# A change to a kernel

A Trainium2 kernel in raw Bass. Each change is traced through the code before it is run; then its result is given, and at the end why.

## The inputs

From the reference program:

~~~python
kernel_name = 'mk_seq_postln_d1_jaxref_r8_6379e1'
_drawn_inputs = setup_inputs
def setup_inputs(seed: int=0):
    np.random.seed(seed)
    _w = jnp.asarray
    def _L0_attn_setup():
        import jax, jax.numpy as jnp
        import numpy as np
        B, S, D_MODEL = (4, 256, 128)
        NUM_HEADS, HEAD_DIM = (16, 64)
        EPS = 1e-06
        key = jax.random.key(seed)
        ks = jax.random.split(key, 6)
        hd = NUM_HEADS * HEAD_DIM
        scale_in = 1.0 / np.sqrt(D_MODEL)
        scale_hd = 1.0 / np.sqrt(hd)
        return {'x': jax.random.normal(ks[0], (B, S, D_MODEL), dtype=jnp.float32), 'w_q': jax.random.normal(ks[1], (D_MODEL, hd), dtype=jnp.float32) * scale_in, 'w_k': jax.random.normal(ks[2], (D_MODEL, hd), dtype=jnp.float32) * scale_in, 'w_v': jax.random.normal(ks[3], (D_MODEL, hd), dtype=jnp.float32) * scale_in, 'w_proj': jax.random.normal(ks[4], (hd, D_MODEL), dtype=jnp.float32) * scale_hd, 'b_proj': jax.random.normal(ks[5], (D_MODEL,), dtype=jnp.float32) * 0.01, 'ln_gamma': jnp.ones((D_MODEL,), dtype=jnp.float32), 'ln_beta': jnp.zeros((D_MODEL,), dtype=jnp.float32)}
    _L0_attn_in = _L0_attn_setup()
    def _L0_ffn_setup():
        import jax, jax.numpy as jnp
        import numpy as np
        DIM = 128
        HIDDEN = 384
        SCALE = 1.0 / 127.0
        def _dequant(w_int, dtype):
            return w_int.astype(dtype) * jnp.asarray(SCALE, dtype)
        key = jax.random.key(seed)
        k_x, k_g, k_u, k_d = jax.random.split(key, 4)
        x = jax.random.normal(k_x, (4, 256, DIM), dtype=jnp.float32)
        w_gate = jax.random.randint(k_g, (HIDDEN, DIM), -127, 128, dtype=jnp.int32)
        w_up = jax.random.randint(k_u, (HIDDEN, DIM), -127, 128, dtype=jnp.int32)
        w_down = jax.random.randint(k_d, (DIM, HIDDEN), -127, 128, dtype=jnp.int32)
        return {'x': x, 'w_gate': w_gate, 'w_up': w_up, 'w_down': w_down}
    _L0_ffn_in = _L0_ffn_setup()
    _d = {'L0_attn_x': _L0_attn_in['x'], 'L0_attn_w_q': _L0_attn_in['w_q'], 'L0_attn_w_k': _L0_attn_in['w_k'], 'L0_attn_w_v': _L0_attn_in['w_v'], 'L0_attn_w_proj': _L0_attn_in['w_proj'], 'L0_attn_b_proj': _L0_attn_in['b_proj'], 'L0_attn_ln_gamma': _L0_attn_in['ln_gamma'], 'L0_attn_ln_beta': _L0_attn_in['ln_beta'], 'L0_ffn_w_gate': _L0_ffn_in['w_gate'], 'L0_ffn_w_up': _L0_ffn_in['w_up'], 'L0_ffn_w_down': _L0_ffn_in['w_down']}
    _x0 = _d['L0_attn_x']
    _d['L0_attn_x'] = jax.random.normal(jax.random.fold_in(jax.random.key(seed), 1), (4, 1024, 128), dtype=_x0.dtype)
    del _x0
    return _d
def setup_inputs(seed=0):
    import zlib
    import numpy as np
    out = dict(_drawn_inputs(seed))
    spreads = {'L0_attn_ln_gamma': (1.0, 0.2), 'L0_attn_ln_beta': (0.0, 0.1)}
    factors = {'L0_attn_b_proj': 6.191}
    for name, (base, spread) in spreads.items():
        noise = np.random.default_rng([zlib.crc32(name.encode()), seed]).standard_normal(out[name].shape)
        drawn = base * np.exp(spread * noise) if base else spread * noise
        out[name] = jnp.asarray(drawn.astype(out[name].dtype))
    for name, factor in factors.items():
        out[name] = (out[name] * factor).astype(out[name].dtype)
    return out
~~~

## The kernel

This version passes the check below. Parts that the changes do not touch are left out, as marked.

~~~python
from contextlib import ExitStack
import concourse.bass as bass
from concourse import mybir
F32 = mybir.dt.float32
F16 = mybir.dt.float16
I32 = mybir.dt.int32
ALU = mybir.AluOpType
ACT = mybir.ActivationFunctionType
AX_X = mybir.AxisListType.X
ROWS = (slice(0, 64), slice(64, 128))
def attention_ffn_program(nc, x, w_q, w_k, w_v, w_proj, b_proj, ln_gamma, ln_beta, w_gate, w_up, w_down, out):
    B, S, D = x.shape
    HD = w_q.shape[1]
    HIDDEN = w_gate.shape[0]
    DH = 64
    T = B * S
    TILES = T // 128
    KT = S // 128
    PB = HD // 128
    PAIRS = B * PB
    HB = HIDDEN // 128
    GROUP = 512
    GT = GROUP // 128
    GROUPS = T // GROUP
    RING = 4
    W_SCALE = 64.0
    Q_SCALE = DH ** -0.5 / W_SCALE
    MAXJ = 2 * KT * 2
    assert D == 128 and S == 1024 and DH * 2 == 128 and PB == 8
    with ExitStack() as ctx:
        def sb(name, shape, dt):
            return ctx.enter_context(nc.sbuf_tensor(name, shape, dt))
        def sem(name):
            return ctx.enter_context(nc.semaphore(name))
        x_tok = sb("x_tok", [128, T], F32)
        y_tok = sb("y_tok", [128, T], F32)
        x_split = sb("x_split", [128, B, 2, S], F16)
        w_split = sb("w_split", [128, PB, 6, 128], F16)
        wp_all = sb("wp_all", [128, PB, D], F32)
        x_slot = sb("x_slot", [128, 2, S], F16)
        w_slot = [sb(f"w_slot{s}", [128, 6, 128], F16) for s in range(2)]
        wp_slot = [sb(f"wp_slot{s}", [128, D], F32) for s in range(2)]
        q_hh = [[sb(f"q_hh{s}{h}", [128, S], F16) for h in range(2)] for s in range(2)]
        q_lm = [[sb(f"q_lm{s}{h}", [128, S], F16) for h in range(2)] for s in range(2)]
        k_hl = [[sb(f"k_hl{s}{h}", [128, S], F16) for h in range(2)] for s in range(2)]
        k_h1 = [[sb(f"k_h1{s}{h}", [128, S], F16) for h in range(2)] for s in range(2)]
        v_slot = [sb(f"v_slot{s}", [128, KT, 128], F32) for s in range(2)]
        probs = sb("probs", [128, RING, 2, S], F32)
        prob_sum = [sb(f"prob_sum{s}", [128, 2, S], F32) for s in range(2)]
        o_raw = [sb(f"o_raw{s}", [128, S], F32) for s in range(2)]
        o_norm = sb("o_norm", [128, S], F32)
        row_sum = sb("row_sum", [128, S], F32)
        row_inv = sb("row_inv", [128, S], F32)
        tile_max = sb("tile_max", [128, MAXJ // 2, 2], F32)
        max16 = sb("max16", [128, MAXJ // 2], F16)
        max_rows = sb("max_rows", [MAXJ // 2, 128], F16)
        ident = sb("ident", [128, 128], F32)
        neg_ident = sb("neg_ident", [128, 128], F16)
        ones64 = sb("ones64", [128, 64], F32)
        b_all = sb("b_all", [128, D], F32)
        gamma_all = sb("gamma_all", [128, D], F32)
        beta_all = sb("beta_all", [128, D], F32)
        wg_t = sb("wg_t", [128, HB, 128], F32)
        wu_t = sb("wu_t", [128, HB, 128], F32)
        wd_t = sb("wd_t", [128, HB, 128], F32)
        stage = probs[:, :, :, :].rearrange("p r h n -> p (r h n)")
        w_stage = [stage[:, k * HD:(k + 1) * HD] for k in range(3)]
        ffn_int = [stage[:, 3 * HD + k * HIDDEN:3 * HD + (k + 1) * HIDDEN].bitcast(I32) for k in range(3)]
        ffn_f = [stage[:, 3 * HD + (3 + k) * HIDDEN:3 * HD + (4 + k) * HIDDEN] for k in range(3)]
        sil = stage[:, 0:HB * GROUP]
        h_buf = [stage[:, (1 + s) * HB * GROUP:(2 + s) * HB * GROUP] for s in range(2)]
# ... lines 72 to 82 left out
        EPS = (1e-6, 1e-5, 1e-5)
        eps_tile = [sb(f"eps_tile{k}", [128, GT], F32) for k in range(3)]
        ps = ctx.enter_context(nc.psum_tensor("ps", [128, 4096], F32))
# ... lines 86 to 89 left out
        side = ps[:, 5 * 512:7 * 512]
# ... lines 91 to 123 left out
        v_kept = sem("v_kept")
        max_scores = sem("max_scores")
        row_max = sem("row_max")
        m_joined = sem("m_joined")
        m_turned = sem("m_turned")
        m_rows = sem("m_rows")
        scores = sem("scores")
        exped = sem("exped")
        weighed = sem("weighed")
        summed = sem("summed")
        o_kept = sem("o_kept")
        summed_late = sem("summed_late")
        sum_spread = sem("sum_spread")
        sum_kept = sem("sum_kept")
        inverted = sem("inverted")
        o_normed = sem("o_normed")
        projected = sem("projected")
        y_added = sem("y_added")
        end_normed = sem("end_normed")
        end_projected = sem("end_projected")
        end_added = sem("end_added")
        norm_parts = [sem(f"norm_parts{k}") for k in range(3)]
        parts_seen = sem("parts_seen")
        norm_stats = [sem(f"norm_stats{k}") for k in range(3)]
        eps_added = [sem(f"eps_added{k}") for k in range(3)]
# ... lines 149 to 164 left out
        NSUM = 2 * (KT - 1)
        LAST = PAIRS - 1
        POINTS = (0, 1, "values 0", 2, 3, "values 1")
        MAX_TILES = {(2, 0): [2], (2, 2): [2], (2, 3): [2], (2, 5): [2],
# ... lines 169 to 173 left out
        MAX_BANKS = [b for at in sorted(MAX_TILES) for b in MAX_TILES[at]]
        assert len(MAX_BANKS) == MAXJ
        V_AT = (1, 5)
        SPREAD_AT = (2, 2)
        O_AT = (4, 3)
        O_TILES = sum(len(MAX_TILES[at]) for at in MAX_TILES if at <= O_AT)
        TURN_AT = (7, 5)
        LAST_O_AT = (7, 4)
        AFTER_SPREAD = next(c for c in range(MAXJ) if MAX_BANKS[c] < 2)
        BEFORE_O = max(c for c in range(O_TILES) if MAX_BANKS[c] < 2)
        AFTER_O = next(c for c in range(O_TILES, MAXJ) if MAX_BANKS[c] < 2)
        NSC = 4 * KT
        LAST_USE = [max(k for k in range(NSC) if k % 3 == b) for b in range(3)]
        block = ctx.enter_context(nc.Block())
        class Pair:
            def __init__(self, eng, i, off):
                self.eng, self.i, self.off, self.kept = eng, i, off, {}
            def times(self, n, more=0):
                if isinstance(self.i, int):
                    return (2 * self.i + self.off) * n + more
                if n not in self.kept:
                    self.kept[n] = self.eng.snap(self.i * (2 * n))
                return self.kept[n] + (self.off * n + more)
            def second(self, n, more=0):
                if isinstance(self.i, int):
                    return (2 * self.i + self.off) // 2 * n + more
                key = ("half", n)
                if key not in self.kept:
                    self.kept[key] = self.eng.snap(self.i * n)
                return self.kept[key] + (self.off // 2 * n + more)
            def batch(self, n, more=0):
                if isinstance(self.i, int):
                    return (2 * self.i + self.off) // PB * n + more
                return self.eng.snap((self.i + self.off // 2) // (PB // 2) * n + more)
            def step(self, by):
                other = Pair(self.eng, self.i, self.off + by)
                other.kept = self.kept
                return other
            def batch_cols(self):
                if isinstance(self.i, int):
                    b = (2 * self.i + self.off) // PB
                    return slice(b * S, (b + 1) * S)
                return bass.ds(self.eng.snap((self.i + self.off // 2) // (PB // 2) * S), S)
            def cols(self):
                if isinstance(self.i, int):
                    g = 2 * self.i + self.off
                    return slice(g * GROUP, (g + 1) * GROUP)
                return bass.ds(self.times(GROUP), GROUP)
            @property
            def number(self):
                return 2 * self.i + self.off if isinstance(self.i, int) else None
            @property
            def begin(self):
                return isinstance(self.i, int) and 2 * self.i + self.off < 1
            @property
            def early(self):
                return isinstance(self.i, int) and 2 * self.i + self.off < 2
            @property
            def parity(self):
                return self.off % 2
        def over_pairs(eng, pair, last_pair):
            for k in range(3):
                pair(Pair(eng, k // 2, k % 2), k, False)
            with eng.Fori(1, (PAIRS - 2) // 2) as i:
                kept = {}
                for off in (1, 2):
                    this = Pair(eng, i, off)
                    this.kept = kept
                    pair(this, 2, False)
            last_pair(Pair(eng, LAST // 2, LAST % 2))
        def alone(eng, step, number):
            step(Pair(eng, 0, number), lambda k: 0 <= number + k < GROUPS)
        def over_groups(eng, step):
            for number in range(2):
                alone(eng, step, number)
            with eng.Fori(1, GROUPS // 2 - 1) as i:
                kept = {}
                for off in range(2):
                    g = Pair(eng, i, off)
                    g.kept = kept
                    step(g, lambda k: True)
            for number in range(GROUPS - 2, GROUPS + 1):
                alone(eng, step, number)
        def split_tiles(a):
            return a.rearrange("p (t d) -> p t d", d=D)
# ... lines 259 to 313 left out
        def _(pool):
            for k, m in enumerate((ident, neg_ident)):
                pool.memset(m[:, :], 0.0).then_inc(made, 1)
                pool.wait_ge(made, 2 * k + 1)
                pool.affine_select(out=m[:, :], in_=m[:, :], compare_op=ALU.not_equal, fill=-1.0 if k else 1.0,
                                   base=0, pattern=[[-1, 128]], channel_multiplier=1).then_inc(made, 1)
            pool.memset(ones64[:, :], 1.0).then_inc(consts, 1)
            pool.memset(minus_half[:, :], -0.5).then_inc(consts, 1)
            pool.memset(zeros[:, :], 0.0).then_inc(consts, 1)
# ... lines 323 to 336 left out
            def norm_o(r, first):
                pool.wait_ge(inverted, r.times(KT, KT))
                pool.wait_ge(o_kept, r.times(1, 1))
                if not first:
                    pool.wait_ge(projected, r.times(1))
                pool.tensor_tensor(o_norm[:, :], o_raw[r.parity][:, :], row_inv[:, :], ALU.mult)\
                    .then_inc(o_normed, 1)
            def pair(p, behind, last):
                tot = prob_sum[p.parity]
                for kt in range(1, KT):
                    for h in range(1 if last else 2):
                        pool.wait_ge(exped, p.times(NSC, 4 * kt + 2 * h + 2))
                        if kt == 1 and behind == 2:
                            pool.wait_ge(sum_spread, p.times(1, -1))
                        if kt == 1:
                            a = probs[:, 0, h, :]
                        else:
                            pool.wait_ge(summed, p.times(NSUM, kt - 1 if last else 2 * (kt - 2) + h + 1))
                            a = tot[:, h, :]
                        pool.tensor_tensor(tot[:, h, :], a, probs[:, kt % RING, h, :], ALU.add).then_inc(summed, 1)
                    if kt == 2 and behind == 2:
                        norm_o(p.step(-2), False)
                    if kt == 3 and last:
                        alone(pool, group, -2)
                    if kt == 5 and last:
                        norm_o(p.step(-1), False)
                if last:
                    alone(pool, group, -1)
# ... lines 365 to 380 left out
            def add_x(g):
                s = g.parity
                pool.wait_ge(t_ready, g.times(1, 1))
                tiles = split_tiles(t_buf[s])
                pool.tensor_tensor(tiles, tiles, gamma_all[:, :].unsqueeze(1).to_broadcast([128, GT, D]), ALU.mult)\
                    .then_inc(gamma_done, 1)
                pool.wait_ge(gamma_done, g.times(1, 1))
                pool.tensor_tensor(r1_buf[s], t_buf[s], x_tok[:, g.cols()], ALU.add).then_inc(r1_ready, 1)
            def group(g, has):
                if has(1):
                    rstd_of(g.step(1), 1, False)
                if has(2):
                    rstd_of(g.step(2), 0, True)
                    add_x(g.step(2))
                if has(-1):
                    rstd_of(g.step(-1), 2, True)
# ... lines 397 to 400 left out
        def _(act):
# ... lines 402 to 412 left out
            for k in range(3):
                act.activation(w_split[:, :, 2 * k, :], w_stage[k].rearrange("p (j n) -> p j n", n=128),
                               ACT.Copy, scale=W_SCALE).then_inc(w_high, 1)
            for b in range(B):
                act.wait_ge(x_turned, b + 1)
                act.activation(x_split[:, b, 0, :], ps[:, b * S:(b + 1) * S], ACT.Copy).then_inc(x_high, 1)
            for k, w_t in enumerate((wg_t, wu_t, wd_t)):
                act.wait_ge(ffn_turned, k + 1)
                act.activation(w_t[:, :, :], ps[:, k * 512:k * 512 + HIDDEN].rearrange("p (j n) -> p j n", n=128),
                               ACT.Copy).then_inc(ffn_kept, 1)
            def keep_q(n):
                act.wait_ge(q_proj, n.times(1, 1))
                for h in range(2):
                    act.activation(q_hh[n.parity][h][ROWS[h], :], side[ROWS[h], :], ACT.Copy, scale=Q_SCALE)\
                       .then_inc(q_high, 1)
            def keep_k(n, h):
                act.wait_ge(k_proj, n.times(1, 1))
                act.activation(k_h1[n.parity][h][ROWS[h], :], side[ROWS[h], :], ACT.Copy, scale=1 / W_SCALE)\
                   .then_inc(k_high, 1)
            def keep_v(n):
                act.wait_ge(v_proj, n.times(1, 1))
                act.activation(v_slot[n.parity][:, :, :], side.rearrange("p (t n) -> p t n", n=128), ACT.Copy,
                               scale=1 / W_SCALE).then_inc(v_kept, 1)
            def keep_max_rows(n, first=False):
                act.wait_ge(m_turned, n.times(1, 1))
                if not first:
                    before = n.step(-1)
                    act.wait_ge(m_here[before.parity], before.second(32, 32))
                act.activation(max_rows[:, :], side_bank[2][0:MAXJ // 2, 0:128], ACT.Copy).then_inc(m_rows, 1)
            def exp(p, kt, j, first, last):
                h, c = j // 2, j % 2
                act.wait_ge(scores, p.times(NSC, 4 * kt + j + 1))
                if c == 0 and (kt >= RING or not first):
                    act.wait_ge(weighed, p.times(KT, kt - RING + 1))
                if c == 0 and kt < RING and not first:
                    act.wait_ge(summed, p.times(NSUM, 2 * (kt - RING) + h + 1))
                elif c == 0 and kt >= RING and not last:
                    act.wait_ge(summed, p.times(NSUM, 2 * max(kt - RING - 1, 0) + h + 1))
                elif c == 0 and kt >= RING:
                    act.wait_ge((summed, summed_late)[h], (1 - h) * LAST * NSUM + max(kt - RING, 1))
                act.activation(probs[:, kt % RING, h, c * 512:(c + 1) * 512], score_bank[(4 * kt + j) % 3], ACT.Exp)\
                   .then_inc(exped, 1)
            def keep_o(q, first):
                act.wait_ge(weighed, q.times(KT, KT))
                if not first:
                    act.wait_ge(o_normed, q.times(1, -1))
                act.activation(o_raw[q.parity][:, :], o_ps, ACT.Copy).then_inc(o_kept, 1)
            def keep_sum(q, first):
                act.wait_ge(sum_spread, q.times(1, 1))
                if not first:
                    act.wait_ge(inverted, q.times(KT))
                act.activation(row_sum[:, :], side, ACT.Copy).then_inc(sum_kept, 1)
            start = Pair(act, 0, 0)
            keep_q(start)
            keep_k(start, 0)
            keep_k(start, 1)
            keep_v(start)
            keep_max_rows(start, True)
            def pair(p, behind, last):
                n, q = p.step(1), p.step(-1)
                first = behind == 0
                if not last:
                    keep_q(n)
                for kt in range(KT):
                    for j in range(4):
                        if kt == 1 and j < 2 and not last:
                            keep_k(n, j)
                        if kt == 2 and j == 2 and behind:
                            keep_sum(q, behind == 1)
                        exp(p, kt, j, first, last)
                    if kt == 0 and behind:
                        keep_o(q, behind == 1)
                    if kt == 1 and not last:
                        keep_v(n)
                    if kt == 4 and last:
                        alone(act, group, -2)
                if not last:
                    keep_max_rows(n)
            def apply(g, k, dst, src, done):
                s = g.parity
                act.wait_ge(shift_done[k], g.times(1, 1))
                for t in range(GT):
                    last = act.activation(dst[:, t, :], src[:, t, :], ACT.Identity, bias=shift[k][s][:, t:t + 1],
                                          scale=rstd[k][s][:, t:t + 1])
                last.then_inc(done, 1)
            def first_norm(g):
                if not g.early:
                    act.wait_ge(r1_ready, g.times(1, -1))
                apply(g, 0, split_tiles(t_buf[g.parity]), split_tiles(y_tok[:, g.cols()]), t_ready)
            def third_norm(g):
                s = g.parity
                act.wait_ge(out_free[s], g.second(16, 16))
                apply(g, 2, split_tiles(out_buf[s]), split_tiles(r2_buf[s]), out_ready)
            def turn_kept(g):
                act.wait_ge(x1_turned, g.times(1, 1))
                act.activation(x1_t[g.parity], turn_ps, ACT.Copy).then_inc(x1_t_kept, 1)
            def silu(g, j):
                act.wait_ge(gated, g.times(HB, j + 1))
                if not g.begin:
                    act.wait_ge(h_ready, g.times(HB, j + 1 - HB))
                act.activation(sil[:, j * GROUP:(j + 1) * GROUP], gate_ps[j], ACT.Silu).then_inc(silu_done, 1)
            def group(g, has):
                if has(0):
                    silu(g, 0)
                if has(2):
                    first_norm(g.step(2))
                if has(0):
                    silu(g, 1)
                if has(1):
                    turn_kept(g.step(1))
                if has(0):
                    silu(g, 2)
                if has(-1):
                    third_norm(g.step(-1))
            over_pairs(act, pair, lambda p: pair(p, 2, True))
            end = Pair(act, LAST // 2, LAST % 2)
            alone(act, group, -1)
            keep_o(end, False)
            keep_sum(end, False)
            over_groups(act, group)
        @block.tensor
        def _(pe):
            pe.wait_ge(made, 4)
            for b in range(B):
                pe.wait_ge(x_loaded[b], 16)
                for t in range(b * KT, (b + 1) * KT):
                    mm = pe.transpose(ps[:, t * 128:(t + 1) * 128], x_tok[:, t * D:(t + 1) * D], ident[:, :])
                mm.then_inc(x_turned, 1)
            pe.wait_ge(x_high, B)
            pe.wait_ge(x_low, B)
            pe.wait_ge(ffn_cast, 3)
            for k in range(3):
                for j in range(HB):
                    mm = pe.transpose(ps[:, k * 512 + j * 128:k * 512 + (j + 1) * 128],
                                      ffn_f[k][:, j * 128:(j + 1) * 128], ident[:, :])
                mm.then_inc(ffn_turned, 1)
            def project(n, k, done):
                w = w_slot[n.parity]
                for t, (wp, xp) in enumerate(((2 * k, 1), (2 * k + 1, 0), (2 * k, 0))):
                    for c in range(2):
                        mm = pe.matmul(side_bank[c], w[:, wp, :], x_slot[:, xp, c * 512:(c + 1) * 512],
                                       start=t == 0, stop=t == 2)
                mm.then_inc(done, 1)
            def project_q(n):
                pe.wait_ge(w_here[n.parity], n.second(16, 16))
                pe.wait_ge(x_here, n.batch(16, 16))
                project(n, 0, q_proj)
            def project_k(n):
                pe.wait_ge(q_high, n.times(2, 2))
                pe.wait_ge(q_low, n.times(2, 2))
                project(n, 1, k_proj)
            def project_v(n):
                pe.wait_ge(k_high, n.times(2, 2))
                pe.wait_ge(k_low, n.times(2, 2))
                w = w_slot[n.parity]
                for t in range(KT):
                    for i, (wp, xp) in enumerate(((4, 1), (5, 0), (4, 0))):
                        mm = pe.matmul(side[:, t * 128:(t + 1) * 128], x_slot[:, xp, t * 128:(t + 1) * 128],
                                       w[:, wp, :], start=i == 0, stop=i == 2)
                mm.then_inc(v_proj, 1)
            def max_tile(n, c, first=False):
                h, qt, half = c // (2 * KT), c // 2 % KT, c % 2
                if MAX_BANKS.index(2) == c and not first:
                    pe.wait_ge(m_rows, n.times(1))
                if c == 0:
                    pe.wait_ge(q_twin, n.times(2, 2))
                    pe.wait_ge(k_twin, n.times(2, 2))
                if MAX_BANKS[c] in MAX_BANKS[:c]:
                    pe.wait_ge(row_max, n.times(MAXJ, c - MAX_BANKS[:c][::-1].index(MAX_BANKS[c])))
                pe.matmul(side_bank[MAX_BANKS[c]], q_hh[n.parity][h][:, qt * 128:(qt + 1) * 128],
                          k_hl[n.parity][h][:, half * 512:(half + 1) * 512], start=True, stop=True)\
                  .then_inc(max_scores, 1)
            def turn_max(n):
                pe.wait_ge(m_joined, n.times(1, 1))
                pe.matmul(side_bank[2][0:MAXJ // 2, 0:128], max16[:, :], neg_ident[:, :], start=True, stop=True)\
                  .then_inc(m_turned, 1)
            def score_high(p, kt, j, first):
                k, h, c = 4 * kt + j, j // 2, j % 2
                if k >= 3:
                    pe.wait_ge(exped, p.times(NSC, k - 2))
                elif not first:
                    pe.wait_ge(exped, p.times(NSC, LAST_USE[k] + 1 - NSC))
                s = p.parity
                pe.matmul(score_bank[k % 3], k_hl[s][h][:, kt * 128:(kt + 1) * 128],
                          q_hh[s][h][:, c * 512:(c + 1) * 512], start=True, stop=False)
            def score_low(p, kt, j):
                k, h, c = 4 * kt + j, j // 2, j % 2
                s = p.parity
                if k == 0:
                    pe.wait_ge(m_here[s], p.second(32, 32))
                pe.matmul(score_bank[k % 3], k_h1[s][h][:, kt * 128:(kt + 1) * 128],
                          q_lm[s][h][:, c * 512:(c + 1) * 512], start=False, stop=True).then_inc(scores, 1)
            def weigh(p, kt, c, first):
                pe.wait_ge(exped, p.times(NSC, 4 * kt + c + 3))
                if kt == 0 and c == 0:
                    pe.wait_ge(v_kept, p.times(1, 1))
                    if not first:
                        pe.wait_ge(o_kept, p.times(1))
                for h in range(2):
                    mm = pe.matmul(o_ps[ROWS[h], c * 512:(c + 1) * 512], v_slot[p.parity][:, kt, ROWS[h]],
                                   probs[:, kt % RING, h, c * 512:(c + 1) * 512],
                                   start=kt == 0, stop=kt == KT - 1)
                if c == 1:
                    mm.then_inc(weighed, 1)
            def spread_sum(q, last=False):
                if last:
                    pe.wait_ge(summed, LAST * NSUM + KT - 1)
                    pe.wait_ge(summed_late, KT - 1)
                else:
                    pe.wait_ge(summed, q.times(NSUM, NSUM))
                for c in range(2):
                    for h in range(2):
                        mm = pe.matmul(side[ROWS[h], c * 512:(c + 1) * 512], ones64[:, :],
                                       prob_sum[q.parity][:, h, c * 512:(c + 1) * 512], start=True, stop=True)
                mm.then_inc(sum_spread, 1)
            def project_o(q):
                pe.wait_ge(o_normed, q.times(1, 1))
                pe.wait_ge(wp_here[q.parity], q.second(16, 16))
                for t in range(KT):
                    mm = pe.matmul(side[:, t * D:(t + 1) * D], o_norm[:, t * 128:(t + 1) * 128],
                                   wp_slot[q.parity][:, :], start=True, stop=True)
                mm.then_inc(projected, 1)
            start = Pair(pe, 0, 0)
            pe.wait_ge(ffn_kept, 3)
            project_q(start)
            project_k(start)
            project_v(start)
            pe.wait_ge(v_kept, 1)
            for c in range(MAXJ):
                max_tile(start, c, True)
            turn_max(start)
            pe.wait_ge(padded, 8)
            pe.wait_ge(consts, 1)
            pe.wait_ge(q_low, 2)
            def pair(p, behind, last):
                n, q, r = p.step(1), p.step(-1), p.step(-2)
                first = behind == 0
                for j in (2, 0, 1):
                    score_high(p, 0, j, first)
                if not last:
                    project_q(n)
                if behind:
                    weigh(q, KT - 1, 0, behind == 1)
                for j in range(3):
                    score_low(p, 0, j)
                if behind:
                    weigh(q, KT - 1, 1, behind == 1)
                score_high(p, 0, 3, first)
                score_low(p, 0, 3)
                if not last:
                    project_k(n)
                c = 0
                for kt in range(1, KT):
                    for point, work in enumerate(POINTS):
                        at = (kt, point)
                        if work in range(4):
                            score_high(p, kt, work, first)
                            score_low(p, kt, work)
                        else:
                            weigh(p, kt - 1, int(work[-1]), first)
                        for _ in () if last else MAX_TILES.get(at, ()):
                            if behind and c == AFTER_SPREAD:
                                pe.wait_ge(sum_kept, q.times(1, 1))
                            if not behind and c == AFTER_SPREAD:
                                pe.wait_ge(v_kept, n.times(1, 1))
                            if behind == 2 and c == AFTER_O:
                                pe.wait_ge(y_added, r.times(1, 1))
                            max_tile(n, c)
                            c += 1
                        if at == V_AT and not last:
                            project_v(n)
                        if at == SPREAD_AT and behind:
                            if not last:
                                pe.wait_ge(v_kept, n.times(1, 1))
                            spread_sum(q)
                        if at == O_AT and behind == 2:
                            if last:
                                pe.wait_ge(sum_kept, q.times(1, 1))
                            else:
                                pe.wait_ge(row_max, n.times(MAXJ, BEFORE_O + 1))
                            project_o(r)
                        if at == LAST_O_AT and last:
                            pe.wait_ge(y_added, r.times(1, 1))
                            project_o(q)
                        if at == TURN_AT and not last:
                            turn_max(n)
# ... lines 699 to 702 left out
            def project_end(half):
                for t in range(KT // 2):
                    part = half * (KT // 2) + t
                    pe.wait_ge(end_normed, part + 1)
                    mm = pe.matmul(down_ps[:, t * D:(t + 1) * D], o_norm[:, part * 128:(part + 1) * 128],
                                   wp_slot[end.parity][:, :], start=True, stop=True)
                mm.then_inc(end_projected, 1)
            def turn(g):
                pe.wait_ge(x1_ready, g.times(1, 1))
                if not g.begin:
                    pe.wait_ge(x1_t_kept, g.times(1))
                for t in range(GT):
                    mm = pe.transpose(turn_ps[:, t * 128:(t + 1) * 128], x1_buf[g.parity][:, t * D:(t + 1) * D],
                                      ident[:, :])
                mm.then_inc(x1_turned, 1)
            def gate_up(g, j):
                if j == 0:
                    pe.wait_ge(x1_t_kept, g.times(1, 1))
                if not g.begin:
                    pe.wait_ge(h_ready, g.times(HB, j + 1 - HB))
                for w_t, dst in ((wg_t, gate_ps), (wu_t, up_ps)):
                    mm = pe.matmul(dst[j], w_t[:, j, :], x1_t[g.parity], start=True, stop=True)
                mm.then_inc(gated, 1)
            def down(g):
                pe.wait_ge(h_ready, g.times(HB, HB))
                if not g.begin:
                    pe.wait_ge(r2_ready, g.times(1))
                for t in range(GT):
                    for j in range(HB):
                        mm = pe.matmul(down_ps[:, t * D:(t + 1) * D],
                                       h_buf[g.parity][:, j * GROUP + t * 128:j * GROUP + (t + 1) * 128],
                                       wd_t[:, j, :], start=j == 0, stop=j == HB - 1)
                mm.then_inc(downed, 1)
            def group(g, has):
                if has(0):
                    gate_up(g, 0)
                if g.number == 0:
                    pe.wait_ge(y_added, LAST)
                    spread_sum(end, True)
                    pe.wait_ge(o_kept, PAIRS)
                if g.number == 1:
                    pe.wait_ge(end_added, 1)
                    project_end(1)
                    pe.wait_ge(end_added, 2)
                if has(-1):
                    down(g.step(-1))
                if has(0):
                    gate_up(g, 1)
                if has(1):
                    turn(g.step(1))
                if g.number == 0:
                    pe.wait_ge(sum_kept, PAIRS)
                if has(0):
                    gate_up(g, 2)
                if g.number == 0:
                    pe.wait_ge(wp_here[end.parity], end.second(16, 16))
                    project_end(0)
            alone(pe, group, -1)
            over_groups(pe, group)
        @block.vector
        def _(dve):
            for s in range(2):
                for h in range(2):
                    other = ROWS[1 - h]
                    dve.memset(k_h1[s][h][other, :], 1.0).then_inc(padded, 1)
                    dve.memset(q_lm[s][h][other, :], 0.0).then_inc(padded, 1)
# ... lines 769 to 782 left out
            def part_q(n):
                s = n.parity
                dve.wait_ge(q_proj, n.times(1, 1))
                for h in range(2):
                    dve.wait_ge(q_high, n.times(2, h + 1))
                    dve.scalar_tensor_tensor(out=q_lm[s][h][ROWS[h], :], in0=side[ROWS[h], :], scalar=Q_SCALE,
                                             in1=q_hh[s][h][ROWS[h], :], op0=ALU.mult, op1=ALU.subtract)\
                       .then_inc(q_low, 1)
                for h in range(2):
                    dve.tensor_copy(q_hh[s][h][ROWS[1 - h], :], q_hh[s][h][ROWS[h], :]).then_inc(q_twin, 1)
            def part_k(n):
                s = n.parity
                dve.wait_ge(k_proj, n.times(1, 1))
                for h in range(2):
                    dve.wait_ge(k_high, n.times(2, h + 1))
                    dve.scalar_tensor_tensor(out=k_hl[s][h][ROWS[1 - h], :], in0=side[ROWS[h], :],
                                             scalar=1 / W_SCALE, in1=k_h1[s][h][ROWS[h], :], op0=ALU.mult,
                                             op1=ALU.subtract).then_inc(k_low, 1)
                for h in range(2):
                    dve.tensor_copy(k_hl[s][h][ROWS[h], :], k_h1[s][h][ROWS[h], :]).then_inc(k_twin, 1)
            def max_tile(n, c):
                dve.wait_ge(max_scores, n.times(MAXJ, c + 1))
                dve.tensor_reduce(tile_max[:, c // 2, c % 2:c % 2 + 1], side_bank[MAX_BANKS[c]], AX_X, ALU.max)\
                   .then_inc(row_max, 1)
            def join_max(n, first=False):
                dve.wait_ge(row_max, n.times(MAXJ, MAXJ))
                if not first:
                    dve.wait_ge(m_turned, n.times(1))
                dve.tensor_tensor(max16[:, :], tile_max[:, :, 0], tile_max[:, :, 1], ALU.max).then_inc(m_joined, 1)
            def invert(q, part, first=False):
                dve.wait_ge(sum_kept, q.times(1, 1))
                if part == 0 and not first:
                    dve.wait_ge(o_normed, q.times(1))
                cols = slice(part * (S // KT), (part + 1) * (S // KT))
                dve.reciprocal(row_inv[:, cols], row_sum[:, cols]).then_inc(inverted, 1)
            def add_y(q):
                dve.wait_ge(projected, q.times(1, 1))
                y = y_tok[:, q.batch_cols()]
                dve.tensor_tensor(y, side, y, ALU.add).then_inc(y_added, 1)
            start = Pair(dve, 0, 0)
            part_q(start)
            part_k(start)
            for c in range(MAXJ):
                max_tile(start, c)
            join_max(start, True)
            dve.wait_ge(y_begun, 2 * B)
            def pair(p, behind, last):
                n, r = p.step(1), p.step(-2)
                for part in range(KT - 1):
                    if behind == 2:
                        invert(r, part, False)
                    if part == 2:
                        part_q(n)
                    if part == 4:
                        part_k(n)
                for c in range(MAXJ):
                    if c == O_TILES and behind == 2:
                        add_y(r)
                    max_tile(n, c)
                    if behind == 2 and c == 0:
                        invert(r, KT - 1, False)
                join_max(n)
            def last_pair(p):
                q, r = p.step(-1), p.step(-2)
                for part in range(KT):
                    invert(r, part)
                inverts = {3: (0, 1, 2), 4: (3, 4, 5), 5: (6, 7)}
                tot = prob_sum[p.parity][:, 1, :]
                for kt in range(1, KT):
                    dve.wait_ge(exped, p.times(NSC, 4 * kt + 4))
                    if kt == 1:
                        dve.wait_ge(sum_spread, p.times(1, -1))
                        a = probs[:, 0, 1, :]
                    else:
                        dve.wait_ge(summed_late, kt - 1)
                        a = tot
                    dve.tensor_tensor(tot, a, probs[:, kt % RING, 1, :], ALU.add).then_inc(summed_late, 1)
                    for part in inverts.get(kt, ()):
                        invert(q, part)
                    if kt == 2:
                        dve.wait_ge(y_added, PAIRS - PB)
                        alone(dve, group, -2)
                    if kt == 5:
                        add_y(r)
                    if kt == 6:
                        alone(dve, group, -1)
                add_y(q)
            def norm_end(*parts_now):
                for part in parts_now:
                    dve.wait_ge(sum_kept, PAIRS)
                    dve.wait_ge(o_normed, LAST)
                    cols = slice(part * (S // KT), (part + 1) * (S // KT))
                    dve.reciprocal(row_inv[:, cols], row_sum[:, cols]).then_inc(inverted, 1)
                for part in parts_now:
                    dve.wait_ge(inverted, LAST * KT + part + 1)
                    dve.wait_ge(o_kept, PAIRS)
                    dve.wait_ge(projected, LAST)
                    cols = slice(part * (S // KT), (part + 1) * (S // KT))
                    dve.tensor_tensor(o_norm[:, cols], o_raw[LAST % 2][:, cols], row_inv[:, cols], ALU.mult)\
                       .then_inc(end_normed, 1)
            def add_end(half):
                dve.wait_ge(end_projected, half + 1)
                y = y_tok[:, (2 * B - 2 + half) * (S // 2):(2 * B - 1 + half) * (S // 2)]
                dve.tensor_tensor(y, down_ps, y, ALU.add).then_inc(end_added, 1)
            def stats_of(g, k, tiles):
                s = g.parity
                for t in range(GT):
                    dve.bn_stats(parts[k][s][:, t, :], tiles[:, t, :]).then_inc(norm_parts[k], 1)
                for t in range(GT):
                    if t == 0:
                        dve.wait_ge(norm_parts[k], g.times(GT, GT))
                        dve.sem_inc(parts_seen, 1)
                    last = dve.bn_aggr(mean_var[k][s][:, t, :], parts[k][s][:, t, :])
                last.then_inc(norm_stats[k], 1)
            def first_norm(g):
                stats_of(g, 0, split_tiles(y_tok[:, g.cols()]))
            def second_stats(g):
                dve.wait_ge(r1_ready, g.times(1, 1))
                stats_of(g, 1, split_tiles(r1_buf[g.parity]))
            def second_apply(g):
                s = g.parity
                dve.wait_ge(rstd_done[1], g.times(1, 1))
                if not g.early:
                    dve.wait_ge(x1_turned, g.times(1, -1))
                    dve.wait_ge(r2_ready, g.times(1, -1))
                for t in range(GT):
                    cols = slice(t * D, (t + 1) * D)
                    last = dve.tensor_scalar(x1_buf[s][:, cols], r1_buf[s][:, cols], mean_var[1][s][:, t, 0:1],
                                             rstd[1][s][:, t:t + 1], ALU.subtract, ALU.mult)
                last.then_inc(x1_ready, 1)
            def hidden(g, j):
                dve.wait_ge(silu_done, g.times(HB, j + 1))
                if not g.early:
                    dve.wait_ge(downed, g.times(1, -1))
                cols = slice(j * GROUP, (j + 1) * GROUP)
                dve.tensor_tensor(h_buf[g.parity][:, cols], up_ps[j], sil[:, cols], ALU.mult).then_inc(h_ready, 1)
            def add_x1(g):
                s = g.parity
                dve.wait_ge(downed, g.times(1, 1))
                if not g.early:
                    dve.wait_ge(out_ready, g.times(1, -1))
                dve.tensor_tensor(r2_buf[s], down_ps, x1_buf[s], ALU.add).then_inc(r2_ready, 1)
            def third_stats(g):
                dve.wait_ge(r2_ready, g.times(1, 1))
                stats_of(g, 2, split_tiles(r2_buf[g.parity]))
            def group(g, has):
                if has(1):
                    second_stats(g.step(1))
                if has(2):
                    first_norm(g.step(2))
                if g.number == 0:
                    norm_end(0, 1)
                if has(0):
                    hidden(g, 0)
                if g.number == 0:
                    norm_end(2, 3)
                if g.number == 1:
                    add_end(1)
                if has(-1):
                    add_x1(g.step(-1))
                if has(1):
                    second_apply(g.step(1))
                if has(-1):
                    third_stats(g.step(-1))
                if has(0):
                    hidden(g, 1)
                if g.number == 0:
                    norm_end(4, 5)
                if has(0):
                    hidden(g, 2)
                if g.number == 0:
                    add_end(0)
                    norm_end(6, 7)
                if g.number == 1:
                    dve.wait_ge(end_added, 2)
            over_pairs(dve, pair, last_pair)
            over_groups(dve, group)
_INS = ['L0_attn_x', 'L0_attn_w_q', 'L0_attn_w_k', 'L0_attn_w_v', 'L0_attn_w_proj', 'L0_attn_b_proj',
        'L0_attn_ln_gamma', 'L0_attn_ln_beta', 'L0_ffn_w_gate', 'L0_ffn_w_up', 'L0_ffn_w_down']
_OUTS = [((4, 1024, 128), 'float32')]
def kernel(**inputs):
# ... lines 964 to 969 left out
    for name in _INS:
        a = _np.ascontiguousarray(inputs[name])
        arrays[f"in_{name}_dram"] = a
        args.append(nc.dram_tensor(f"in_{name}_dram", a.shape, _mybir.dt.from_np(a.dtype), kind="ExternalInput").ap())
    for i, (shape, dtype) in enumerate(_OUTS):
        dt = _mybir.dt.from_np(_np.dtype(dtype))
        args.append(nc.dram_tensor(f"out_{i}_dram", shape, dt, kind="ExternalOutput").ap())
# ... lines 977 to 980 left out
~~~

## The check

Each version is built for the chip and then run in the instruction-level simulator with its race detector on. The run must end, and the outputs must be finite and agree with the reference within bounds. A version can fail by a data race, a semaphore race, a deadlock, NaN or inf, wrong values, a read of memory that it has not written, or a refusal by the build. The simulator fills memory that was never written with NaN and refuses most reads of bytes that still belong to an earlier tile. The race detector takes semaphore waits and drains, with what follows from them, as order. Queue order serves between TensorE's matmuls and transposes, except in the row-tile case below; on another engine it does not order a compute instruction's write after an earlier compute instruction's read, whatever the distance. It also counts as data races, when nothing orders them, two engines on one PSUM bank and 32-partition quadrant, reads included; two matmuls from different row tiles of one tiling mode into one bank and quadrant; and two Pool instructions in which different Q7 cores both read or both write the same 16 partitions, the cores being counted from each operand's start partition. A wait on an engine's compute instruction covers its earlier compute instructions. Most reads of SBUF or PSUM bytes last written under another tensor's name are refused, padding included.

## Change 1, to the kernel above

~~~diff
--- before.py
+++ after.py
@@ -47,16 +47,17 @@
         v_slot = [sb(f"v_slot{s}", [128, KT, 128], F32) for s in range(2)]
         probs = sb("probs", [128, RING, 2, S], F32)
         prob_sum = [sb(f"prob_sum{s}", [128, 2, S], F32) for s in range(2)]
+        sum_split = sb("sum_split", [128, 2, 2, S], F16)
         o_raw = [sb(f"o_raw{s}", [128, S], F32) for s in range(2)]
         o_norm = sb("o_norm", [128, S], F32)
-        row_sum = sb("row_sum", [128, S], F32)
+        row_sum = [sb(f"row_sum{s}", [128, S], F32) for s in range(2)]
         row_inv = sb("row_inv", [128, S], F32)
         tile_max = sb("tile_max", [128, MAXJ // 2, 2], F32)
         max16 = sb("max16", [128, MAXJ // 2], F16)
         max_rows = sb("max_rows", [MAXJ // 2, 128], F16)
         ident = sb("ident", [128, 128], F32)
         neg_ident = sb("neg_ident", [128, 128], F16)
-        ones64 = sb("ones64", [128, 64], F32)
+        ones64 = sb("ones64", [128, 64], F16)
         b_all = sb("b_all", [128, D], F32)
         gamma_all = sb("gamma_all", [128, D], F32)
         beta_all = sb("beta_all", [128, D], F32)
@@ -133,6 +134,8 @@
         summed = sem("summed")
         o_kept = sem("o_kept")
         summed_late = sem("summed_late")
+        sum_high = sem("sum_high")
+        sum_low = sem("sum_low")
         sum_spread = sem("sum_spread")
         sum_kept = sem("sum_kept")
         inverted = sem("inverted")
@@ -457,11 +460,19 @@
                 if not first:
                     act.wait_ge(o_normed, q.times(1, -1))
                 act.activation(o_raw[q.parity][:, :], o_ps, ACT.Copy).then_inc(o_kept, 1)
+            def split_sum(q, h, first, last=False):
+                if last:
+                    act.wait_ge((summed, summed_late)[h], (1 - h) * LAST * NSUM + KT - 1)
+                else:
+                    act.wait_ge(summed, q.times(NSUM, NSUM - 1 + h))
+                if not first:
+                    act.wait_ge(sum_spread, q.times(1))
+                act.activation(sum_split[:, 0, h, :], prob_sum[q.parity][:, h, :], ACT.Copy).then_inc(sum_high, 1)
             def keep_sum(q, first):
                 act.wait_ge(sum_spread, q.times(1, 1))
                 if not first:
-                    act.wait_ge(inverted, q.times(KT))
-                act.activation(row_sum[:, :], side, ACT.Copy).then_inc(sum_kept, 1)
+                    act.wait_ge(inverted, q.times(KT, -KT))
+                act.activation(row_sum[q.parity][:, :], side, ACT.Copy).then_inc(sum_kept, 1)
             start = Pair(act, 0, 0)
             keep_q(start)
             keep_k(start, 0)
@@ -482,6 +493,9 @@
                         exp(p, kt, j, first, last)
                     if kt == 0 and behind:
                         keep_o(q, behind == 1)
+                    if kt == 1 and behind:
+                        split_sum(q, 0, behind == 1)
+                        split_sum(q, 1, behind == 1)
                     if kt == 1 and not last:
                         keep_v(n)
                     if kt == 4 and last:
@@ -528,6 +542,8 @@
             end = Pair(act, LAST // 2, LAST % 2)
             alone(act, group, -1)
             keep_o(end, False)
+            split_sum(end, 0, False, True)
+            split_sum(end, 1, False, True)
             keep_sum(end, False)
             over_groups(act, group)
         @block.tensor
@@ -614,16 +630,15 @@
                                    start=kt == 0, stop=kt == KT - 1)
                 if c == 1:
                     mm.then_inc(weighed, 1)
-            def spread_sum(q, last=False):
-                if last:
-                    pe.wait_ge(summed, LAST * NSUM + KT - 1)
-                    pe.wait_ge(summed_late, KT - 1)
-                else:
-                    pe.wait_ge(summed, q.times(NSUM, NSUM))
+            def spread_sum(q):
+                pe.wait_ge(sum_high, q.times(2, 2))
+                pe.wait_ge(sum_low, q.times(2, 2))
                 for c in range(2):
-                    for h in range(2):
-                        mm = pe.matmul(side[ROWS[h], c * 512:(c + 1) * 512], ones64[:, :],
-                                       prob_sum[q.parity][:, h, c * 512:(c + 1) * 512], start=True, stop=True)
+                    for part in (1, 0):
+                        for h in range(2):
+                            mm = pe.matmul(side[ROWS[h], c * 512:(c + 1) * 512], ones64[:, :],
+                                           sum_split[:, part, h, c * 512:(c + 1) * 512],
+                                           start=part == 1, stop=part == 0)
                 mm.then_inc(sum_spread, 1)
             def project_o(q):
                 pe.wait_ge(o_normed, q.times(1, 1))
@@ -738,7 +753,7 @@
                     gate_up(g, 0)
                 if g.number == 0:
                     pe.wait_ge(y_added, LAST)
-                    spread_sum(end, True)
+                    spread_sum(end)
                     pe.wait_ge(o_kept, PAIRS)
                 if g.number == 1:
                     pe.wait_ge(end_added, 1)
@@ -814,7 +829,11 @@
                 if part == 0 and not first:
                     dve.wait_ge(o_normed, q.times(1))
                 cols = slice(part * (S // KT), (part + 1) * (S // KT))
-                dve.reciprocal(row_inv[:, cols], row_sum[:, cols]).then_inc(inverted, 1)
+                dve.reciprocal(row_inv[:, cols], row_sum[q.parity][:, cols]).then_inc(inverted, 1)
+            def split_sum(q, h):
+                dve.wait_ge(sum_high, q.times(2, h + 1))
+                dve.tensor_tensor(sum_split[:, 1, h, :], prob_sum[q.parity][:, h, :], sum_split[:, 0, h, :],
+                                  ALU.subtract).then_inc(sum_low, 1)
             def add_y(q):
                 dve.wait_ge(projected, q.times(1, 1))
                 y = y_tok[:, q.batch_cols()]
@@ -828,24 +847,30 @@
             dve.wait_ge(y_begun, 2 * B)
             def pair(p, behind, last):
                 n, r = p.step(1), p.step(-2)
-                for part in range(KT - 1):
+                for part in range(5):
                     if behind == 2:
                         invert(r, part, False)
                     if part == 2:
                         part_q(n)
                     if part == 4:
                         part_k(n)
+                if behind:
+                    split_sum(p.step(-1), 0)
                 for c in range(MAXJ):
                     if c == O_TILES and behind == 2:
                         add_y(r)
                     max_tile(n, c)
-                    if behind == 2 and c == 0:
-                        invert(r, KT - 1, False)
+                    if behind and c == 0:
+                        split_sum(p.step(-1), 1)
+                    if behind == 2 and c < 3:
+                        invert(r, 5 + c, False)
                 join_max(n)
             def last_pair(p):
                 q, r = p.step(-1), p.step(-2)
                 for part in range(KT):
                     invert(r, part)
+                split_sum(q, 0)
+                split_sum(q, 1)
                 inverts = {3: (0, 1, 2), 4: (3, 4, 5), 5: (6, 7)}
                 tot = prob_sum[p.parity][:, 1, :]
                 for kt in range(1, KT):
@@ -872,7 +897,7 @@
                     dve.wait_ge(sum_kept, PAIRS)
                     dve.wait_ge(o_normed, LAST)
                     cols = slice(part * (S // KT), (part + 1) * (S // KT))
-                    dve.reciprocal(row_inv[:, cols], row_sum[:, cols]).then_inc(inverted, 1)
+                    dve.reciprocal(row_inv[:, cols], row_sum[LAST % 2][:, cols]).then_inc(inverted, 1)
                 for part in parts_now:
                     dve.wait_ge(inverted, LAST * KT + part + 1)
                     dve.wait_ge(o_kept, PAIRS)
@@ -926,6 +951,10 @@
                 dve.wait_ge(r2_ready, g.times(1, 1))
                 stats_of(g, 2, split_tiles(r2_buf[g.parity]))
             def group(g, has):
+                if g.number == 0:
+                    end = Pair(dve, LAST // 2, LAST % 2)
+                    for h in range(2):
+                        split_sum(end, h)
                 if has(1):
                     second_stats(g.step(1))
                 if has(2):
~~~

### Trace

**Step 1. Hunks.**
- Buffers: `sum_split` [128,2,2,1024] F16, 8192 B per partition. `row_sum` becomes two buffers, +4096 B. `ones64` becomes F16, -128 B.
- Semaphores: `sum_high`, `sum_low`.
- ACT: new `split_sum` writes `sum_split[:,0,h]`. `keep_sum` writes `row_sum[q.parity]` and waits `inverted` at `q.times(KT,-KT)`. Calls come after kt=1 and at the end.
- PE: `spread_sum` does eight fp16 matmuls into `side` (banks 5 and 6), waiting `sum_high` and `sum_low`. The `summed` and `summed_late` waits go.
- DVE: `invert` and `norm_end` read `row_sum` by parity. `split_sum` writes `sum_split[:,1,h]`. Inverts 5 to 7 move behind max tiles 0 to 2. Calls are added in `pair`, in `last_pair` and in group 0.

**Step 2. Space.** Printed tensors before the change:
- x_tok, y_tok and x_split, 49152.
- w_split 12288, wp_all 4096, x_slot 4096, w_slot 3072, wp_slot 1024.
- The q and k sets 32768, v_slot 8192, probs 32768, prob_sum 16384, o_raw 8192.
- o_norm, row_sum and row_inv, 12288.
- Small ones 1440, bias/gamma/beta 1536, FFN weights 4608.

That is 191904 B, and eps_tile adds 48. With +12160 the printed part is 204112 B, against about 212992 usable (the Trainium skill, SBUF). Lines 72 to 82 are left out, so the total cannot be formed. About 8.9 KB remains for them, which suffices if the large group buffers are views; this stays a residual risk.

**Step 3. Operands.** `memset` of 1.0 in F16 is legal. The matmul takes `ones64` F16 [128,64] and a moving F16 [128,512], giving 64 partitions by 512 fp32 in one bank. The DVE subtract takes fp32 and fp16 SBUF inputs, both starting at partition 0, and writes fp16 to SBUF. ACT Copy goes fp32 to fp16 in SBUF. All are allowed.

**Step 4. Do the interleaved groups clear each other?** For c=0 the order is part 1 h=0 (start), part 1 h=1 (start), part 0 h=0, part 0 h=1. `ROWS[0]` is quadrants 0 and 1, `ROWS[1]` quadrants 2 and 3. The Trainium skill, PSUM, says `first_mm` clears the bank only on the quadrants written, so h=1's start leaves h=0's bits set. The part 0 matmuls add. All use row tile 0, and only the column tile differs. Closed.

**Step 5. Numerics.** Are the sums in fp16 range? Probabilities have the row maximum subtracted, so eight summed terms stay near 8 or less, far below 65504. High plus low carries about 22 bits, with fp32 accumulation. The sign is right: low = prob_sum - high, then both are added. Neither overflow nor visible error follows.

**Step 6. `sum_split`, one buffer.** Pair p=1: q=0, ACT `first`, waits `summed` 13 and 14. Pool increments h=0 then h=1 per kt, so h=0's last is 13 and h=1's is 14. p=2: q=1, `summed` 27 and 28, `sum_spread` 1. p=9: q=8, `summed` 125 and 126, `sum_spread` 8. That last value means spread 7 has read both parts, and spread 7 itself waited `sum_low` 16, so DVE's reads of the high part were finished too. DVE waits `sum_high` 2q+h+1 before writing the low part, and ACT reached that only after `sum_spread` q. Reads by PE are covered by 2q+2 on both semaphores. The overwrites are ordered.

**Step 7. `prob_sum` reuse.** PE no longer reads it. Pool's pair p writes `tot` at kt=1 after `sum_spread` p-1, which is spread p-2. That spread waited `sum_high` and `sum_low` 2(p-1), so both new readers are done. In the last pair DVE waits 30 in the same way for h=1. DVE's read of Pool's bytes is ordered through ACT, whose high copy waited for `summed`. Closed.

**Step 8. `row_sum` by parity.** `keep_sum(q)` overwrites what `invert(q-2)` read. Needed count: 8(q-2)+8 = 8(q-1), exactly `q.times(KT,-KT)`. q=1 waits 0 and writes the untouched buffer 1; q=2 waits 8; q=15 waits 112, the end of pair 13. `norm_end` reads `row_sum[1]`, which `keep_sum(end)` wrote; `sum_kept` 32 covers it. `row_inv` is still guarded at part 0 by `o_normed`, and in `norm_end` by `o_normed` 31.

**Step 9. Invert count.** The first loop gives parts 0 to 4, and c=0, 1, 2 give 5, 6, 7, so eight per pair. `part_q` at 2 and `part_k` at 4 still fall inside `range(5)`, also when behind is 0 or 1. Pool's 8(r+1) wait is therefore reachable.

**Step 10. Cycle in a middle pair?** DVE's first split waits for ACT after the kt=1 exps. Those need PE's kt=1 scores, issued before `project_v(n)`, whose `k_low` came from `part_k` before the split. ACT's split waits for Pool to end pair q, which waits only on exps of q and on `norm_o(q-2)`. DVE reaches the inverts for the latter in pair q after max tile c=2, which PE issues at (2,3). PE at (2,0) issues tile c=0; DVE reduces it and runs split h=1, so PE's `sum_low` wait at (2,2) is met. At (2,2) tile c=1 waits `row_max` of c=0, also done. The `v_kept` wait there needs ACT's `keep_v`, which follows the splits. ACT reaches `keep_sum` after two kt=2 exps, whose scores PE issued at points 0 and 1. No cycle.

**Step 11. Could the late invert starve exps?** Pool's `norm_o(r)` stands after kt=2, when 4 sums are posted. Exps at kt 4 and 5 need 1 or 2, kt=6 needs 3 or 4. Only kt=7 needs more, long after tile c=2 at (2,3). `project_o(r)` at (4,3) also comes later. Closed.

**Step 12. Last pair.** DVE inverts 29, then splits q=30, waiting `sum_high` 61 and 62 from ACT after kt=1. ACT's kt=4 wait on `summed_late` 1 comes later. PE's (2,2) spread gets `sum_low` 62. DVE at kt=3 waits `sum_kept` 31, which follows that spread.

**Step 13. Tail.** ACT waits `summed` 31*14+7=441 (Pool does h=0 only, seven times) and `summed_late` 7, plus `sum_spread` 31. DVE's group 0 begins with both splits of pair 31, counts 31 and 32, before `second_stats(1)`. PE runs `gate_up(0,0)`, waits `y_added` 31 from `last_pair`, then spreads. ACT's group -1 needs `turn(0)`, fed by DVE inside kt=6, which does not wait for the new splits. `norm_end` follows spread and keep. Silu's overwrite of `probs` is ordered, since ACT itself waited for `weighed`, `summed` and `summed_late`. `g.number` is None in the loop, so the splits run once.

**Step 14. Bank conflicts.** `spread_sum` writes banks 5 and 6 after `v_kept` n, or at the end after `y_added` 15. Later tiles in them wait `sum_kept` at `AFTER_SPREAD`; the last pair's `project_o(r)` waits `sum_kept` too. The splits touch only SBUF.

**Step 15. Weighing.** No ordering, count or cycle fault was found. The riskiest access is ACT's overwrite of single-buffered `sum_split`, closed by `act.wait_ge(sum_spread, q.times(1))` with PE's `sum_low` wait. What remains is the unseen SBUF total. The forecast is that the version passes.

Verdict before the run: it passes the check (chance of passing: 88 in 100).

### Result

The version passed the check.

## Why change 1 passed

A near version failed with a data race:

~~~text
RaceCondition: Single-core race (core 0)
READ(sum_split) without proper synchronization with prior op WRITE(sum_split) which is Activation instruction #1372, but this READ is only synchronized with Activation instructions through #1371.
Prior Instruction I-1869 : ACT Activation wait:S[sum_spread]>=31 out=[dt.float16@sum_split_set:[[4096, 128], [1, 1024]]] in=[dt.float32@prob_sum1_set:[[2048, 128], [1, 1024]], 0, 1, 0] func=ActivationFunctionType.Copy  update:S[sum_high]++1
[cut]
~~~

From that version to this one:

~~~diff
--- before.py
+++ after.py
@@ -51,5 +51,5 @@
         o_raw = [sb(f"o_raw{s}", [128, S], F32) for s in range(2)]
         o_norm = sb("o_norm", [128, S], F32)
-        row_sum = sb("row_sum", [128, S], F32)
+        row_sum = [sb(f"row_sum{s}", [128, S], F32) for s in range(2)]
         row_inv = sb("row_inv", [128, S], F32)
         tile_max = sb("tile_max", [128, MAXJ // 2, 2], F32)
@@ -472,6 +472,6 @@
                 act.wait_ge(sum_spread, q.times(1, 1))
                 if not first:
-                    act.wait_ge(inverted, q.times(KT))
-                act.activation(row_sum[:, :], side, ACT.Copy).then_inc(sum_kept, 1)
+                    act.wait_ge(inverted, q.times(KT, -KT))
+                act.activation(row_sum[q.parity][:, :], side, ACT.Copy).then_inc(sum_kept, 1)
             start = Pair(act, 0, 0)
             keep_q(start)
@@ -543,6 +543,6 @@
             alone(act, group, -1)
             keep_o(end, False)
+            split_sum(end, 0, False, True)
             split_sum(end, 1, False, True)
-            split_sum(end, 0, False, True)
             keep_sum(end, False)
             over_groups(act, group)
@@ -830,5 +830,5 @@
                     dve.wait_ge(o_normed, q.times(1))
                 cols = slice(part * (S // KT), (part + 1) * (S // KT))
-                dve.reciprocal(row_inv[:, cols], row_sum[:, cols]).then_inc(inverted, 1)
+                dve.reciprocal(row_inv[:, cols], row_sum[q.parity][:, cols]).then_inc(inverted, 1)
             def split_sum(q, h):
                 dve.wait_ge(sum_high, q.times(2, h + 1))
@@ -898,5 +898,5 @@
                     dve.wait_ge(o_normed, LAST)
                     cols = slice(part * (S // KT), (part + 1) * (S // KT))
-                    dve.reciprocal(row_inv[:, cols], row_sum[:, cols]).then_inc(inverted, 1)
+                    dve.reciprocal(row_inv[:, cols], row_sum[LAST % 2][:, cols]).then_inc(inverted, 1)
                 for part in parts_now:
                     dve.wait_ge(inverted, LAST * KT + part + 1)
~~~

The easiest place to break is the tail. `sum_high` only counts; it does not name a half. DVE's group 0 runs `split_sum(end, h)` with h=0 first, and `dve.wait_ge(sum_high, q.times(2, h + 1))` gives 63 and then 64 for pair 31. A count of 63 must therefore mean that ACT's h=0 copy has landed. In this version ACT calls `split_sum(end, 0, False, True)` before `split_sum(end, 1, False, True)`, so it does.

The near version had those calls reversed. There 63 meant h=1 was written, while DVE read `sum_split[:, 0, 0, :]`. The message fits: the read is synchronized through Activation #1371 and the missing write is #1372, the second copy of the pair. Its input, `prob_sum1`, is an odd pair's buffer. That the reader is DVE's h=0 subtract is likely, since the message does not print it. The message also prints `sum_spread>=31`, which is what the code's `q.times(1)` gives for pair 31, the end pair.

The deciding rule comes from the code and the message: a wait on a count does not cover the increments after that count. The `row_sum` edits do not bear on this race. Other pairs already copied h=0 first.

On a chip. No chip run of this version is shown, and a pass in the simulator leaves that open.

The trace in hindsight. The forecast was right. Step 6 has the needed mapping (`sum_high` 2q+h+1), but step 13 gives only "counts 31 and 32", where pair 31 has 63 and 64, and never matches ACT's tail order to DVE's, the point on which the near version failed.

Step 10 is false in "which waits only on exps of q and on `norm_o(q-2)`": Pool also waits on `sum_spread` at kt=1 and on its own `summed`. Step 14 is false in "after `v_kept` n, or at the end after `y_added` 15": the end waits for `y_added` 31, and the last pair's spread of pair 30 has neither wait. There `sum_low` 62 covers DVE's earlier reads of `side`.

Step 2 rested on left-out lines; the build's success settles the space doubt.

To carry over. When a buffer's halves share one counting semaphore, match the producer's order of halves with the half each consumer count stands for, at every call site, tail included.
